# A change to a kernel

A Trainium2 kernel in raw Bass. Each change is traced through the code before it is run; then its result is given, and at the end why.

## The inputs

The reference program's inputs, by name, type and shape:

~~~text
L0_attn_hidden_states: float32 [4, 1024, 256]
L0_attn_Wqa: float32 [256, 192]
L0_attn_Wqb: float32 [192, 2048]
L0_attn_Wkva: float32 [256, 128]
L0_attn_Wkvb: float32 [64, 3072]
L0_attn_Wo: float32 [2048, 256]
L0_ffn_gate_w: float32 [16, 256]
L0_ffn_w_gate_up: float32 [16, 256, 352]
L0_ffn_w_down: float32 [16, 176, 256]
L0_ffn_shared_gate_up: float32 [256, 704]
L0_ffn_shared_down: float32 [352, 256]
~~~

## The kernel

This version passes the check below. Parts that the changes do not touch are left out, as marked.

~~~python
from collections import namedtuple
from contextlib import ExitStack
import numpy as np
import concourse.bass as bass
from concourse import mybir
ALU = mybir.AluOpType
ACT = mybir.ActivationFunctionType
AX_X = mybir.AxisListType.X
F32, F16, BF16 = mybir.dt.float32, mybir.dt.float16, mybir.dt.bfloat16
I32, U32 = mybir.dt.int32, mybir.dt.uint32
ds = bass.ds
P = 128
B, S, D = 4, 1024, 256
H, QL, NOPE, ROPE, VD = 16, 192, 64, 64, 128
C = 64
HD = NOPE + ROPE
TB = S // P
NT = B * TB
KD = D // P
NQ = H * HD
E, I_E, TOPK = 16, 176, 2
SI = 2 * I_E
# ... lines 23 to 33 left out
UB = sum(UNITS)
UPRE = [sum(UNITS[:i]) for i in range(TB)]
# ... lines 36 to 46 left out
def units(t):
    return UNITS[t % TB]
def unit_of(t, u):
    return UB * (t // TB) + UPRE[t % TB] + u
def shares_rope(n):
    return n < 2 or n % TB in (2, 3)
def half_unit(t, u):
    return H * (t // TB) + u
LONG = {"lat": (0, 2), "pe0": (1, 2), "pe1": (2, 2), "q0": (3, 2), "q1": (4, 2), "gate": (5, 2), "up": (6, 2), "up_hi": (6, 2),
        "out": (7, 2), "half": (8, 3), "half_hi": (9, 2), "other_hi": (1, 2), "down": (10, 2)}
# ... lines 57 to 65 stand in the diff
def places_in(t):
    return START if t == 0 else SIDE[t % TB]
def due(name, tile, t, k, sub):
    if not has(tile):
        return False
    return (k, sub) == (None, None) if not has(t) else places_in(t)[name] == (k, sub)
def side_jobs():
    order = []
    for t in range(-2, NT + 2):
        jobs = [(name, tile) for name, tile in (("lat", t + 2), ("pe0", t + 2), ("pe1", t + 2), ("q0", t + 2), ("q1", t + 2),
                                                ("gate", t - 2), ("up", t - 2), ("out", t - 1), ("down", t - 2)) if has(tile)]
# ... lines 77 to 82 stand in the diff
SEED = 1597463007.0
SEED_K = SEED - 3 * 2.0 ** 23
A_Q, A_KV, A_O, A_SG, A_SD, A_R, A_GU, A_D = range(8)
class Steps:
    def __init__(self, eng, sem, per, first):
        self.eng, self.sem, self.per, self.first, self.n = eng, sem, per, first, 0
    def do(self, ins, after_wait=None):
        self.n += 1
# ... lines 91 to 95 left out
def build(nc, x, wqaT, wqb_peT, wqb_nopeT, wkva, wkT, wvT, wo, gateT, wgu, wd, wsg, wsd,
# ... lines 97 to 99 left out
    with ctx:
# ... lines 101 to 107 left out
        cos_sb = sb("cos_sb", [P, TB, ROPE], F32)
        sin_sb = sb("sin_sb", [P, TB, ROPE], F32)
# ... lines 110 to 113 left out
        tri16 = sb("tri16", [P, P], F16)
        ones16 = sb("ones16", [P, P], F16)
# ... lines 116 to 120 left out
        weights = sb("weights", [P, sum(sizes)], F16)
        starts = [sum(sizes[:k]) for k in range(len(sizes))]
# ... lines 123 to 133 left out
        f_att, f_root, f_q, f_k, f_out, f_sgh, f_sd, f_guh, f_ed = (fac[:, k:k + 1] for k in range(9))
# ... lines 135 to 157 left out
        ckv = sb("ckv", [P, 2, TB, C], F16)
# ... lines 159 to 167 left out
        x1 = sb("x1", [P, 2, D], F32)
        xs2 = sb("xs2", [P, 2, TOPK, ROW], F16)
        x2T = sb("x2T", [P, 2, KD, P], F16)
        gate = sb("gate", [P, SI], F32)
        hid = sb("hid", [P, SI], F32)
        hs = sb("hs", [P, 2, 3 * P], F16)
        hT = sb("hT", [P, 2, 3, P], F16)
        den = sb("den", [P, D], F32)
# ... lines 176 to 179 left out
        pick = sb("pick", [P, TOPK, E], F32)
        picked = sb("picked", [P, E], F16)
        place_k = sb("place_k", [P, TOPK, E], F32)
        slot_f = sb("slot_f", [P, TOPK], F32)
        slot = sb("slot", [P, 2, TOPK], I32)
        used = sb("used", [P, E], F32)
        dest_f = sb("dest_f", [P, TOPK], F32)
        s_ps = ctx.enter_context(nc.psum_tensor("s_ps", [P, 4, 512], F32))
        t_ps = ctx.enter_context(nc.psum_tensor("t_ps", [P, 2, 512], F32))
        of_ps = ctx.enter_context(nc.psum_tensor("of_ps", [P, 2, 512], F32))
        o_ps, f_ps = of_ps[:, 0, :], of_ps[:, 1, :]
        tt = [t_ps[:, g, :].bitcast(F16) for g in range(2)]
        ot = of_ps[:, 0, :].bitcast(F16)
# ... lines 193 to 199 stand in the diff
                   used_ready pads tab_ready tab_made tab_turned gu_amax gu_red gu_scale split
                   m_xT m_xTs m_gu m_gate m_q m_hid m_hi m_lo m_hT m_hTs m_down m_y
                   passed c_w w_exp c_sum c_y0 c_out dense_in""".split()
        s = namedtuple("Signals", names)(*(sem(n) for n in names))
        w_gu = [sem(f"gate_up_in{k}") for k in range(KD)]
        xin = [sem(f"x_in{k}") for k in range(XS)]
        k_in = [sem(f"keys_in{k}") for k in range(KS)]
        k0_in = sem("first_keys_in")
# ... lines 208 to 236 left out
        SPLITS = [
# ... lines 238 to 246 left out
        SPLIT_AT = {at_: slice(FIRST + a, FIRST + b)
                    for at_, (a, b) in {(1, 0): (0, 1), (1, 1): (1, 2), (1, 2): (2, 3), (1, 3): (3, 4), (2, 0): (4, 6)}.items()}
# ... lines 249 to 257 left out
        PIECES = [(ga[:, n * PIECE:(n + 1) * PIECE], P) for n in range(GU_PIECES)]
# ... lines 259 to 307 left out
        first_e = sb("first_e", [P, E], F32)
        w_s, w_t = xn[:, 0:NT], xn[:, NT:2 * NT]
        w_k = xn[:, 2 * NT:4 * NT].rearrange("p (t k) -> p t k", k=TOPK)
        early_pe = [qT[:, k, :, :].rearrange("p a n -> p (a n)").bitcast(F32)[:, 0:NPE].rearrange("p (h r) -> p h r", r=ROPE)
                    for k in range(2)]
        early_qs = pT[:, :, :, :, :].rearrange("p a b g n -> p (a b g n)").rearrange("p (s h d) -> p s h d", s=2, h=H)
        def qs_of(n):
            return early_qs if n == 1 else qs
        def pe_of(n):
# ... lines 317 to 328 stand in the diff
        @block.sync
        def _(sp):
            def load(dst, src, done):
                sp.dma_start(dst, src).then_inc(done, 16)
            load(r_nopeT[0:NOPE], wqb_nopeT[0:NOPE], s.w_k)
            load(r_wkT, wkT, s.w_k)
            load(r_wqaT[:, 0, :], wqaT[0:P, :], s.w_a)
            load(r_wqaT[0:QLB, 1, :], wqaT[P:QL, :], s.w_a)
# ... lines 337 to 342 left out
            def store_dense(q):
                sp.wait_ge(s.dense_done, q + 1)
                sp.dma_start(dense[q * P:(q + 1) * P, :], den[:, :]).then_inc(stored[q % 2], 16)
            def load_x(m):
                sp.wait_ge(s.ln1_done, 2 * (m - XS + 1))
                sp.dma_start(x_sb[:, m % XS, :], x[m * P:(m + 1) * P, :]).then_inc(xin[m % XS], 16)
            def load_residual(p):
                if has(p - 2):
                    sp.wait_ge(s.dense_done, p - 1)
                sp.dma_start(x1[:, p % 2, :], x[p * P:(p + 1) * P, :]).then_inc(x1_in[p % 2], 16)
            def turn_x(m):
                sp.wait_ge(s.ln1_done, 2 * (m + 1))
                if has(m - 3):
                    sp.wait_ge(s.side_made, JOB["q1", m - 3] + 1)
                sp.dma_start_transpose(xT[:, m % 3].rearrange("p a k n -> p (a k) n"), xs[:, :]).then_inc(s.xT_in, 16)
            def turn_x2(p):
                sp.wait_ge(s.ln2_done, 2 * (p + 1))
                if has(p - 1):
                    sp.wait_ge(s.side_made, JOB["up", p - 1] + 1)
                sp.dma_start_transpose(x2T[:, :, :, :].rearrange("p a k n -> p (a k) n"),
                                       xs2[:, p % 2, 0, 0:2 * D]).then_inc(s.x2T_in, 16)
            def turn_queries(n):
                sp.wait_ge(s.rope_done, n + 1)
                for name in ("q0", "q1"):
                    sp.wait_ge(*released(name, n))
                if has(n - 2):
                    sp.wait_ge(s.s_made, 2 * (unit_of(n - 2, units(n - 2) - 1) + 1))
                sp.dma_start_transpose(qT[:, n % 2].rearrange("p s (h n) -> p (s h) n", n=P),
                                       qs_of(n).rearrange("p s h d -> p (s h d)")).then_inc(q_in[n % 2], 16)
            def turn_keys(n):
                sp.wait_ge(s.rope_done, n + 1)
                i = n % TB
                if i == 0 and has(n - TB):
                    sp.wait_ge(s.s_made, 2 * unit_of(n - TB + 1, 0))
# ... lines 377 to 384 left out
            def turn_output(p, hh):
                sp.wait_ge(s.lo_o, 2 * p + hh + 1)
                if has(p - 1):
                    sp.wait_ge(s.side_made, JOB["out", p - 1] + 1)
                sp.dma_start_transpose(oT[:, hh], os_[:, :, :].rearrange("p a n -> p (a n)")).then_inc(s.oT_in, 16)
            def turn_hidden(q):
                sp.wait_ge(s.lo_h, q + 1)
                if has(q - 1):
                    sp.wait_ge(s.side_made, JOB["down", q - 1] + 1)
                sp.dma_start_transpose(hT[:, :, :, :].rearrange("p a k n -> p (a k) n"),
                                       hs[:, :, :].rearrange("p a n -> p (a n)")).then_inc(s.hT_in, 16)
            def section(t):
                n, p, q, m = t + 2, t - 1, t - 2, t + 4
                i = t % TB if has(t) else None
# ... lines 399 to 430 left out
                if i == TB - 1 and has(t + 1):
                    turn_keys(t + 1)
                    turn_first_keys(t + 1)
                if has(n) and i >= 4:
                    if n % TB > 0:
# ... lines 436 to 470 left out
            sp.wait_ge(s.s_made, 2 * unit_of(NT - 1, units(NT - 1)))
# ... lines 472 to 519 left out
        def norm(eng, n, p, between=None):
# ... lines 521 to 523 left out
            st_ = Steps(eng, s.ln_s, LN_STEPS, lambda per, k: per * n + k)
            eng.wait_ge(s.stats, n + 1)
            st_.do(eng.tensor_scalar(var, ln_mv[:, k0:k1, 1], EPS, None, ALU.add))
            st_.do(eng.tensor_scalar(y.bitcast(I32), var.bitcast(I32), -0.5, SEED, ALU.mult, ALU.add))
            for _ in range(NEWTON):
                st_.do(eng.tensor_tensor(u, y, var, ALU.mult))
                st_.do(eng.tensor_tensor(u, u, y, ALU.mult))
                st_.do(eng.tensor_scalar(u, u, -0.5, 1.5, ALU.mult, ALU.add))
# ... lines 532 to 535 left out
            if has(p):
# ... lines 537 to 539 left out
                parts.append((1, x1[:, p % 2, :], row[:, 0:D], row[:, D:2 * D], p, s.ln2_done))
            if has(n):
                if n > 0:
                    eng.wait_ge(s.xT_in, 16 * n)
                parts.append((0, x_sb[:, n % XS, :], xs[:, 0:D], xs[:, D:2 * D], n, s.ln1_done))
# ... lines 545 to 551 left out
            eng.sem_inc(s.normed, 1)
        def rope_cos(n):
            return cos_sb[:, n % TB, :].unsqueeze(1).broadcast_to([P, H + 1, ROPE])
        @block.tensor
        def _(pe_):
            def mm(o, a, b, start, stop):
                return pe_.matmul(o, a, b, start=start, stop=stop)
            def busy(o, ones_, count):
                for _ in range(count):
                    mm(o, ones_[:, 0:P], ones_, True, True)
            def busy_id(o, count):
                for _ in range(count):
                    mm(o, id16[:, :], id16[:, :].unsqueeze(1).broadcast_to([P, 4, P]), True, True)
# ... lines 565 to 567 left out
            for h in range(H // 2):
                bank, at_ = h // 4, (h % 4) * 2 * C
                mm(of_ps[:, bank, at_:at_ + 2 * C], r_nopeT[:, h, 0:P], r_wkT[:, h, :], True, True)
                last = mm(t_ps[0:QLB, bank, at_:at_ + 2 * C], r_nopeT[:, h, P:QL], r_wkT[:, h, :], True, True)
            last.then_inc(s.qb_made, 1)
            pe_.wait_ge(s.w_a, 16 * 4)
            for m in range(KD):
                for n, c in enumerate(WQ_ORDER):
# ... lines 576 to 581 left out
                    mm(s_ps[:, c, :], r_wqaT[:, 0, m * P:(m + 1) * P], src[:, 0, cc], True, False)
                    mm(s_ps[:, c, :], r_wqaT[0:QLB, 1, m * P:(m + 1) * P], src[0:QLB, 1, cc], False,
                       True).then_inc(s.wq_made, 1)
            def fold_out(first, last):
                pe_.wait_ge(s.w_o, 16 * 2)
                for pair in range(first, last):
                    if pair >= 2:
                        pe_.wait_ge(s.wo_copied, pair - 1)
                    for h in range(4 * pair, 4 * pair + 4):
                        made = mm(t_ps[h % 2 * C:(h % 2 + 1) * C, pair % 2, h % 4 // 2 * D:][:, 0:D], r_wvT[:, h, :], r_wo[:, h, :],
                                  True, True)
                    made.then_inc(s.wo_made, 1)
            def split_product(o, lhs, rhs, done):
                n = len(done)
                first = True
                for k in done:
                    for a, b in ((0, 0), (0, 1), (1, 0)):
                        last = mm(o, lhs(a, k), rhs(b, k), first, k == done[-1] and a == 1)
# ... lines 600 to 607 stand in the diff
                    if use > 0:
                        pe_.wait_ge(first_free[k], use)
                else:
                    side_bank(name, n)
                pe_.wait_ge(s.xT_in, 16 * (n + 1))
                split_product(bank_of(name, n)[:, 0:w], lambda a, k: xT[:, n % 3, a, k, :], lambda b, k: wq[:, b, k, c0:c0 + w],
                              list(range(KD))).then_inc(s.side_made, 1)
            def latent(n):
                project(n, "lat", NQ, 2 * C)
            def gates(q):
                side_bank("gate", q)
# ... lines 619 to 621 left out
                split_product(f_ps[:, SI:SI + E], lambda a, k: x2T[:, a, k, :], lambda b, k: wr_sb[:, b, k, :], list(range(KD)))
                split_product(f_ps[:, 0:SI], lambda a, k: x2T[:, a, k, :], lambda b, k: wsg_sb[:, b, k, 0:SI],
                              list(range(KD))).then_inc(s.side_made, 1)
            def ups(q):
                side_bank("up", q)
                split_product(f_ps[:, 0:SI], lambda a, k: x2T[:, a, k, :], lambda b, k: wsg_sb[:, b, k, SI:2 * SI],
                              list(range(KD))).then_inc(s.side_made, 1)
            def out_projection(p):
                if p == 0:
                    pe_.wait_ge(s.lo_made, FIRST + 2)
                side_bank("out", p)
                pe_.wait_ge(s.oT_in, 32 * (p + 1))
                n = H // 4
                split_product(f_ps[:, 0:D], lambda a, k: oT[:, k // n, n * a + k % n, :], lambda b, k: wout[:, b, k, :],
                              list(range(H // 2))).then_inc(s.side_made, 1)
# ... lines 637 to 648 stand in the diff
                if due("lat", n, t, k, sub):
                    latent(n)
                if due("pe0", n, t, k, sub):
                    project(n, "pe0", H * NOPE, 512)
                if due("pe1", n, t, k, sub):
                    project(n, "pe1", H * NOPE + 512, 512)
                if due("q0", n, t, k, sub):
                    project(n, "q0", 0, 512)
                if due("q1", n, t, k, sub):
                    project(n, "q1", 512, 512)
                if due("gate", q, t, k, sub):
                    gates(q)
                if due("up", q, t, k, sub):
# ... lines 662 to 664 left out
                if due("down", q, t, k, sub):
                    down(q)
            def scores(t, u, h):
                i = t % TB
                G, par, L = GROUP[i], u % 2, (i + 1) * P
                if u == 0 and h == 0:
                    pe_.wait_ge(q_in[t % 2], 16 * (t // 2 + 1))
                    pe_.wait_ge(k_in[t % KS], 16 * (t // KS + 1))
                    if i == 1:
                        pe_.wait_ge(k0_in, 16 * (t // TB + 1))
                for g, j0, j1 in halves(i)[h]:
                    base = 1024 * par + s_off(i, g)
                    c0, c1 = j0 * P, j1 * P
                    for a, b in ((0, 0), (0, 1), (1, 0)):
                        last = mm(s_flat[:, base + c0:base + c1], qT[:, t % 2, a, (u * G + g) * P:(u * G + g + 1) * P],
                                  kT[:, b, c0:c1] if i else k0T[:, b, c0:c1], a + b == 0, a == 1 and c1 < L)
                    if c1 == L:
                        last = mm(s_flat[:, base + L - P:base + L], idbf[:, :], maskbf[:, :], False, True)
                last.then_inc(s.s_made, 1)
            def scores_ahead(t, k, h):
                if k + 2 < units(t):
                    scores(t, k + 2, h)
                elif has(t + 1):
                    scores(t + 1, k + 2 - units(t), h)
# ... lines 689 to 692 left out
            def turn(t, u, h):
                i, g_ = t % TB, unit_of(t, u)
# ... lines 695 to 698 left out
                for c, (g, j) in enumerate(half_tiles(i, h)):
                    last = pe_.transpose(t_ps[:, h, c * P:(c + 1) * P],
                                         probs[:, u % 2, g * L + j * P:g * L + (j + 1) * P], id32[:, :])
                last.then_inc(s.p_made, 1)
            def values(t, u):
                i, g_ = t % TB, unit_of(t, u)
                G, U = GROUP[i], units(t)
                if u == 0:
# ... lines 707 to 712 stand in the diff
                        head = (u * G + g) % (H // 2)
                        for a, b in ((0, 0), (0, 1), (1, 0)):
                            last = mm(o_ps[:, head * C:(head + 1) * C], pT[:, u % 2, a, h, c * P:(c + 1) * P], ckv[:, b, j, :],
# ... lines 716 to 722 stand in the diff
                last.then_inc(s.tab_turned, 1)
            def values_behind(t, k):
                if k > 0:
                    values(t, k - 1)
                elif has(t - 1):
                    values(t - 1, units(t - 1) - 1)
            def section(t):
                if not has(t):
# ... lines 731 to 733 left out
                for k in range(units(t)):
# ... lines 735 to 743 left out
                    if (t, k) == (NT - 1, 13):
                        turn_table(1, ("down", NT - 3))
                side(t, units(t), 0)
# ... lines 747 to 749 left out
            pe_.transpose(f_ps[0:2, 0:P], amax[:, 0:2], id32[:, :]).then_inc(s.amax_turned, 1)
            pe_.wait_ge(s.amax_spread, 1)
            mm(f_ps[:, P:P + 2], ones_r[:, :], diag_w[:, :], True, True).then_inc(s.amax_turned, 1)
            busy_id(s_ps[:, 1, :], 10)
            columns = {"pe0": H * NOPE, "pe1": H * NOPE + 512, "q0": 0, "q1": 512}
            for n in range(2):
# ... lines 756 to 758 left out
                for k, name in enumerate(FIRST_JOBS[1:]):
                    if n == 0:
                        pe_.wait_ge(s.lo_made, k + 2)
                    if (n, name) == (0, "pe1"):
# ... lines 763 to 772 left out
            values(NT - 1, units(NT - 1) - 1)
# ... lines 774 to 782 left out
            def expert_up(n, par, e):
                pe_.wait_ge(s.m_xTs, n + 1)
                split_product(s_ps[:, par, 0:2 * I_E], lambda a, k: xgT[:, par, a, k, :],
# ... lines 786 to 794 left out
            def expert_down(n, par, e):
# ... lines 796 to 798 left out
                split_product(s_ps[:, 2 + par, 0:D], lambda a, k: m_hT_sb[:, a, k, :],
# ... lines 800 to 815 left out
            pe_.wait_ge(s.o_ready, 2 * NT)
            for n in range(EARLY):
# ... lines 818 to 827 left out
                if n == 2:
                    down(NT - 2)
# ... lines 830 to 833 left out
                if n == 14:
                    down(NT - 1)
                if n == 18:
                    turn_table(2, ("down", NT - 1))
# ... lines 838 to 857 left out
        def _(act):
# ... lines 859 to 881 left out
            def hi_parts(splits):
                for raw, hi, lo, rows, col in splits:
                    act.activation(hi[0:rows], raw[0:rows], ACT.Copy, scale=winv[0:rows, col:col + 1]).then_inc(s.hi_made, 1)
# ... lines 885 to 891 left out
            def latent_copies(n):
                act.wait_ge(s.side_made, JOB["lat", n] + 1)
                if n > 1:
                    act.wait_ge(s.rope_done, n)
                if n >= KS:
                    act.wait_ge(k_in[n % KS], 16 * (n // KS))
                    if (n - KS) % TB == 0:
                        act.wait_ge(k0_in, 16 * ((n - KS) // TB + 1))
                    act.wait_ge(s.ckv_ready, n - KS + 1)
                bank = bank_of("lat", n)
                scaled(pe_of(n)[:, H, :], bank[:, C:2 * C], f_k)
                scaled(ks_sb[:, n % KS, 0, 0:C], bank[:, 0:C], f_k).then_inc(s.hi_q, 1)
            def rope_copy(n, g):
                act.wait_ge(s.side_made, JOB[f"pe{g}", n] + 1)
                if n > 1 and g == 0:
                    act.wait_ge(s.rope_done, n)
                scaled(pe_of(n)[:, 8 * g:8 * g + 8, :], bank_of(f"pe{g}", n).rearrange("p (h r) -> p h r", r=ROPE),
                       f_q).then_inc(released(f"pe{g}", n)[0], 1)
            def query_hi(n, g):
                act.wait_ge(s.side_made, JOB[f"q{g}", n] + 1)
                if n > 1 and g == 0:
                    act.wait_ge(q_in[(n - 1) % 2], 16 * ((n - 1) // 2 + 1))
                scaled(qs_of(n)[:, 0, 8 * g:8 * g + 8, 0:NOPE], bank_of(f"q{g}", n).rearrange("p (h r) -> p h r", r=NOPE),
                       f_q).then_inc(s.hi_q, 1)
            def rope_hi(n):
                act.wait_ge(s.rot_s, 3 * n + 2)
                copy(ks_sb[:, n % KS, 0, C:HD], pe_of(n)[:, H, :])
                copy(qs_of(n)[:, 0, :, NOPE:HD], pe_of(n)[:, 0:H, :]).then_inc(s.rot_s, 1)
            def gate_act(q):
# ... lines 921 to 927 stand in the diff
            def out_hi(p, hh):
                act.wait_ge(s.o_ready, 2 * p + hh + 1)
                if 2 * p + hh > 0:
                    act.wait_ge(s.oT_in, 16 * (2 * p + hh))
                copy(os_[:, 0, :], o_sb[:, :]).then_inc(s.hi_o, 1)
            def side(t, k=None, sub=None):
                n, p, q = t + 2, t - 1, t - 2
                if due("lat", n, t, k, sub):
                    latent_copies(n)
                if due("pe0", n, t, k, sub):
                    rope_copy(n, 0)
                if due("pe1", n, t, k, sub):
                    rope_copy(n, 1)
                if due("q0", n, t, k, sub):
                    query_hi(n, 0)
                if due("q1", n, t, k, sub):
                    query_hi(n, 1)
                if due("gate", q, t, k, sub):
# ... lines 946 to 954 left out
            def exps(t, u, h):
                i, par, g_ = t % TB, u % 2, unit_of(t, u)
# ... lines 957 to 970 left out
            def exps_ahead(t, k, h):
                if k + 1 < units(t):
# ... lines 973 to 975 left out
            def prob_hi(t, u, h):
# ... lines 977 to 981 left out
                w = P * len(half_tiles(t % TB, h))
# ... lines 983 to 995 left out
            def section(t):
                for k in range(units(t)):
# ... lines 998 to 1010 left out
                side(t, units(t), 0)
# ... lines 1012 to 1064 left out
            for n in range(EARLY):
# ... lines 1066 to 1070 left out
                if n == 22:
                    for par in range(2):
                        act.wait_ge(stored[par], 16 * NT // 2)
                    act.wait_ge(s.side_made, JOB["down", NT - 1] + 1)
# ... lines 1075 to 1091 left out
        def _(dve):
# ... lines 1093 to 1098 left out
            def constants():
# ... lines 1100 to 1103 left out
                dve.tensor_copy(tri16[:, :], probs[:, 0, 0:P])
                dve.memset(ones16[:, :], 1.0)
                dve.memset(ones_r[:, :], 1.0)
                dve.memset(hs[:, :, :], 0.0)
                dve.tensor_scalar(iota_k_sb[:, :], iota_k_sb[:, :], float(P - 1), None, ALU.add)
# ... lines 1109 to 1112 left out
                dve.tensor_scalar(used[:, :], iota_e_sb[:, :], float(LIST), None, ALU.mult)
# ... lines 1114 to 1122 left out
            def lo_parts(first, last):
                for k in range(first, last):
                    raw, hi, lo, rows, col = SPLITS[k]
                    dve.wait_ge(s.hi_made, k + 1)
                    dve.scalar_tensor_tensor(lo[0:rows], raw[0:rows], winv[0:rows, col:col + 1], hi[0:rows],
                                             ALU.mult, ALU.subtract).then_inc(s.lo_made, 1)
            def first_weights():
# ... lines 1130 to 1132 left out
                others = {5: (r_wsg, A_SG), 6: (r_wsd, A_SD), 7: (r_wr, A_R)}
                for n in range(8):
# ... lines 1135 to 1138 left out
                    if n in others:
                        if n == 5:
                            dve.wait_ge(s.w_b, 16 * 4)
                        raw, col = others[n]
# ... lines 1143 to 1150 left out
                link(dve.tensor_reduce(top_w[:, :], f_ps[0:2, 0:P], AX_X, ALU.max))
                dve.tensor_scalar(diag_w[:, :], id32[0:2, 0:2], top_w[:, 0:1], None, ALU.mult).then_inc(s.amax_spread, 1)
                dve.wait_ge(s.amax_turned, 2)
                scales(slice(0, 2), f_ps[:, P:P + 2])
                dve.sem_inc(s.scales, 1)
                link(dve.tensor_scalar(f_att, wamp[:, A_Q:A_Q + 1], wamp[:, A_KV:A_KV + 1], HD ** -0.5, ALU.mult, ALU.mult))
                link(dve.tensor_scalar(f_root.bitcast(I32), f_att.bitcast(I32), -0.5, SEED_K, ALU.mult, ALU.add))
# ... lines 1158 to 1168 left out
            def other_scales():
# ... lines 1170 to 1173 left out
                link(dve.tensor_scalar(f_sd, wamp[:, A_SG:A_SG + 1], wamp[:, A_SG:A_SG + 1], 0.5 / HSCALE, ALU.mult, ALU.mult))
                link(dve.tensor_scalar(f_sd, f_sd, wamp[:, A_SD:A_SD + 1], None, ALU.mult))
                dve.sem_inc(s.scales, 1)
            def expert_magnitudes(first, last):
# ... lines 1178 to 1182 left out
                for n in range(first, last):
                    src, rows = PIECES[n]
                    ins = largest(amax_e[0:rows, n:n + 1], src)
# ... lines 1186 to 1197 left out
            def latent_lo(n):
                dve.wait_ge(s.hi_q, 3 * n + 1)
                dve.scalar_tensor_tensor(ks_sb[:, n % KS, 1, 0:C], bank_of("lat", n)[:, 0:C], f_k, ks_sb[:, n % KS, 0, 0:C],
                                         ALU.mult, ALU.subtract).then_inc(released("lat", n)[0], 1)
            def latent_copy(n):
                dve.wait_ge(*released("lat", n))
                dve.scalar_tensor_tensor(ckv[:, :, n % TB, :], ks_sb[:, n % KS, :, 0:C], 1.0, ks_sb[:, n % KS, :, 0:C], ALU.mult,
                                         ALU.max).then_inc(s.ckv_ready, 1)
            def query_lo(n, g):
                dve.wait_ge(s.hi_q, 3 * n + 2 + g)
                hs_ = slice(8 * g, 8 * g + 8)
                q = qs_of(n)
                dve.scalar_tensor_tensor(q[:, 1, hs_, 0:NOPE], bank_of(f"q{g}", n).rearrange("p (h r) -> p h r", r=NOPE), f_q,
                                         q[:, 0, hs_, 0:NOPE], ALU.mult, ALU.subtract).then_inc(released(f"q{g}", n)[0], 1)
            def rope_sum(n):
                dve.wait_ge(s.rope_s, 6 * n + 6)
                pe_n = pe_of(n)
                dve.tensor_tensor(pe_n, pe_n, rope_cos(n), ALU.mult).then_inc(s.rot_s, 1)
                dve.wait_ge(s.rot_s, 3 * n + 1)
                dve.tensor_tensor(pe_n, pe_n, rot2, ALU.add).then_inc(s.rot_s, 1)
            def rope_lo(n):
                dve.wait_ge(s.rot_s, 3 * n + 3)
                dve.tensor_tensor(ks_sb[:, n % KS, 1, C:HD], pe_of(n)[:, H, :], ks_sb[:, n % KS, 0, C:HD], ALU.subtract)
                q = qs_of(n)
                dve.tensor_tensor(q[:, 1, :, NOPE:HD], pe_of(n)[:, 0:H, :], q[:, 0, :, NOPE:HD], ALU.subtract).then_inc(s.rope_done, 1)
            def out_norm(p, hh):
                U = units(p)
# ... lines 1225 to 1230 left out
                dve.tensor_tensor(o_sb[:, :].rearrange("p (h c) -> p h c", c=C), o_ps.rearrange("p (h c) -> p h c", c=C),
                                  rsum[:, :].unsqueeze(2).broadcast_to([P, H // 2, C]), ALU.mult).then_inc(s.o_ready, 1)
# ... lines 1233 to 1235 left out
            def residual(p):
                dve.wait_ge(s.side_made, JOB["out", p] + 1)
                dve.wait_ge(x1_in[p % 2], 16 * (p // 2 + 1))
                dve.scalar_tensor_tensor(x1[:, p % 2, :], f_ps[:, 0:D], f_out, x1[:, p % 2, :],
                                         ALU.mult, ALU.add).then_inc(s.side_free, 1)
            def means(n, p):
                if n > 0:
                    dve.wait_ge(s.normed, n)
                if has(n):
# ... lines 1245 to 1251 stand in the diff
                if has(n):
                    last = dve.bn_aggr(ln_mv[:, 0, :], ln_st[:, 0, 0:6])
                if has(p):
                    last = dve.bn_aggr(ln_mv[:, 1, :], ln_st[:, 1, 0:6])
                last.then_inc(s.stats, 1)
            def gate_hidden(q):
                dve.wait_ge(s.gate_done, q + 1)
                dve.tensor_scalar(lg_all[:, q, :], f_ps[:, SI:SI + E], wamp[:, A_R:A_R + 1], None, ALU.mult).then_inc(s.lg_done, 1)
                if q > 0:
                    dve.wait_ge(s.lo_h, q)
                dve.scalar_tensor_tensor(hid[:, :], gate[:, :], 1.0, f_ps[:, 0:SI], ALU.add, ALU.mult).then_inc(s.side_free, 1)
            def router(q):
                dve.wait_ge(s.lg_done, q + 1)
                dve.max(top_all[:, q, :], lg_all[:, q, :]).then_inc(s.top_s, 1)
                if q > 0:
                    dve.wait_ge(s.mask_ready, q)
                dve.wait_ge(s.top_s, q + 1)
                dve.max_index(top_ix[:, :], top_all[:, q, :], lg_all[:, q, :]).then_inc(s.ix_ready, 1)
            def up_hidden(q):
                dve.wait_ge(s.side_made, JOB["up", q] + 1)
# ... lines 1272 to 1298 stand in the diff
                if due("q1", n, t, k, sub):
                    query_lo(n, 1)
                if due("gate", q, t, k, sub):
                    gate_hidden(q)
                    router(q)
                if shares_rope(n) and due("rope_sum", n, t, k, sub):
                    rope_sum(n)
                if due("up", q, t, k, sub):
                    up_hidden(q)
                if shares_rope(n) and due("rope_lo", n, t, k, sub):
# ... lines 1309 to 1316 stand in the diff
                    out_lo(p, 1)
                if due("half", t, t, k, sub):
                    out_norm(t, 0)
                if due("out", p, t, k, sub):
                    residual(p)
                    means(t + 4, p)
                if t == 0 and (k, sub) == (1, 3):
                    means(4, -1)
                if due("down", q, t, k, sub):
                    places(q)
            def maxima(t, u):
                i, par, g_ = t % TB, u % 2, unit_of(t, u)
# ... lines 1329 to 1333 left out
            def half_maxima(t, u):
                i, par, g_ = t % TB, u % 2, unit_of(t, u)
                G = GROUP[i]
                for h in range(2):
                    dve.wait_ge(s.s_made, 2 * g_ + h + 1)
                    bank = s_ps[:, 2 * par + h, :]
                    if G == 1:
                        _, j0, j1 = halves(i)[h][0]
                        last = dve.tensor_reduce(smax[:, par, h:h + 1], bank[:, 0:(j1 - j0) * P], AX_X, ALU.max, negate=True)
                    else:
                        n = G // 2
                        view = bank.rearrange("p (g n) -> p g n", g=n)[:, :, 0:(i + 1) * P]
# ... lines 1346 to 1352 left out
            def unit_maxima(t, u):
                if SPLIT_MAX[t % TB] and units(t) > 2:
# ... lines 1355 to 1357 left out
            def maxima_ahead(t, k):
                if k + 2 < units(t):
                    unit_maxima(t, k + 2)
                elif has(t + 1):
                    unit_maxima(t + 1, k + 2 - units(t))
            def prob_lo(t, u, h):
                w = P * len(half_tiles(t % TB, h))
# ... lines 1365 to 1371 left out
            latent_copy(0)
# ... lines 1373 to 1376 left out
            latent_copy(1)
# ... lines 1378 to 1383 left out
            dve.sem_inc(s.side_free, 2 * len(FIRST_JOBS))
# ... lines 1385 to 1398 left out
            def full_blocks():
                link(dve.scalar_tensor_tensor(cnt[:, :], iota_e_sb[:, :], -float(LIST), used[:, :], ALU.mult, ALU.add))
                link(dve.tensor_tensor(cmp_k[:, :, :], cnt[:, :].unsqueeze(2).broadcast_to([P, E, NT]),
                                       iota_k_sb[:, :].unsqueeze(1).broadcast_to([P, E, NT]), ALU.is_gt))
                link(dve.tensor_reduce(tiles_e[:, :], cmp_k[:, :, :], AX_X, ALU.add))
            def block_of_slot():
                link(dve.tensor_scalar(ge[:, :], ends[:, :], iota_p_sb[:, 0:1], None, ALU.is_le))
                dve.tensor_reduce(t_exp, ge[:, :], AX_X, ALU.add)
                link(dve.tensor_tensor_reduce(jumped[:, :], ge[:, :], jump[:, :], 1.0, 0.0, ALU.mult, ALU.add, t_row))
            def early_blocks():
                dve.wait_ge(s.normed, NT)
                dve.wait_ge(s.slot_s, 2 * (NT - 2))
                full_blocks()
            def early_table():
                link(dve.tensor_tensor_scan(ends[:, :], ones_e[:, :], tiles_e[:, :], 0.0, ALU.mult, ALU.add))
                link(dve.tensor_scalar(jump[:, :], tiles_e[:, :], -float(P), float(LIST), ALU.mult, ALU.add))
            def early_slots():
                block_of_slot()
                link(dve.scalar_tensor_tensor(t_row, iota_p_sb[:, 0:1], float(P), t_row, ALU.mult, ALU.add))
                dve.sem_inc(s.tab_made, 1)
            def taken_blocks():
                link(dve.tensor_tensor(taken[:, :], tiles_e[:, :], ends[:, :], ALU.subtract))
                link(dve.tensor_scalar(taken[:, :], taken[:, :], float(EARLY), 0.0, ALU.add, ALU.max))
                link(dve.tensor_tensor(taken[:, :], taken[:, :], tiles_e[:, :], ALU.min))
                dve.tensor_tensor(steps_e[:, 0:E - 1], taken[:, 1:E], taken[:, 0:E - 1], ALU.subtract)
                dve.tensor_tensor(base_p[:, :], taken[:, 0:1], iota_p_sb[:, 0:1], ALU.add)
                link(dve.tensor_scalar(steps_e[:, E - 1:E], taken[:, E - 1:E], -1.0, None, ALU.mult))
                link(dve.tensor_scalar(steps_e[:, :], steps_e[:, :], float(P), float(LIST), ALU.mult, ALU.add))
            def later_blocks():
                full_blocks()
                dve.scalar_tensor_tensor(tab[0:1, 0, FULL:NMT], tiles_e[0:1, :], float(P), first_e[0:1, :], ALU.mult, ALU.add)
                dve.tensor_copy(tab[0:1, 1, FULL:NMT], iota_e_sb[0:1, :])
                link(dve.tensor_tensor(left_e[:, :], tiles_e[:, :], taken[:, :], ALU.subtract))
                link(dve.tensor_tensor_scan(ends[:, :], ones_e[:, :], left_e[:, :], 0.0, ALU.mult, ALU.add))
                link(dve.scalar_tensor_tensor(jump[:, :], left_e[:, :], -float(P), steps_e[:, :], ALU.mult, ALU.add))
            def later_table():
                block_of_slot()
                link(dve.scalar_tensor_tensor(t_row, base_p[:, :], float(P), t_row, ALU.mult, ALU.add))
# ... lines 1437 to 1439 left out
            def store_table(k, first, last):
                dve.wait_ge(s.tab_turned, k)
                link(dve.tensor_copy(tab[:, :, first:last], f_ps[0:1, 0:2 * P].rearrange("p (a n) -> p a n", a=2)[:, :, 0:last - first]))
                dve.sem_inc(s.tab_ready, 1)
            def section(t):
                for k in range(units(t)):
# ... lines 1446 to 1465 left out
                side(t, units(t), 0)
# ... lines 1467 to 1469 left out
            def expert_product(n, par):
                dve.wait_ge(s.m_gate, n + 1)
                dve.scalar_tensor_tensor(m_m[:, :], m_g[:, :], 1.0, s_ps[:, par, 0:I_E], ALU.add, ALU.mult).then_inc(s.m_q, 1)
# ... lines 1473 to 1531 left out
            link(dve.tensor_reduce(w_s[:, :], w_e[:, :, :], AX_X, ALU.add))
# ... lines 1533 to 1535 left out
            def add_result(j, k):
                for c in range(CT):
                    tile = j * CT + c
                    last = dve.scalar_tensor_tensor(dense_sb[:, tile, :], c_in[j % CB][:, k, c, :], w_k[:, tile, k:k + 1],
                                                    dense_sb[:, tile, :], ALU.mult, ALU.add)
# ... lines 1541 to 1549 left out
        def _(pool):
# ... lines 1551 to 1562 left out
                    gu, d = (w[:, k, one].rearrange("p e s j -> p s (e j)") for w in (wgu_sb, wd_sb))
                    pool.tensor_tensor(gu_w, raw, winv[:, A_GU:A_GU + 1].broadcast_to([P, 2 * I_E]), ALU.mult)
                    step(3 * k + 1, pool.tensor_tensor(d_w[0:KE], raw_d, winv[0:KE, A_D:A_D + 1].broadcast_to([KE, D]), ALU.mult))
                    pool.tensor_copy(gu[:, 0, :], gu_w)
                    step(3 * k + 2, pool.tensor_copy(d[0:KE, 0, :], d_w[0:KE]))
                    pool.tensor_tensor(gu[:, 1, :], gu_w, gu[:, 0, :], ALU.subtract)
                    step(3 * k + 3, pool.tensor_tensor(d[0:KE, 1, :], d_w[0:KE], d[0:KE, 0, :], ALU.subtract))
            EXPERTS_IN = {14: [0], 15: [1, 2], 20: [3], 21: [4, 5], 22: [6, 7], 23: [8, 9], 28: [10], 29: [11, 12], 30: [13, 14, 15]}
            def experts_in(t):
# ... lines 1572 to 1582 stand in the diff
                    sin_b = sin_sb[:, n % TB, k:ROPE:2].unsqueeze(1).broadcast_to([P, H + 1, ROPE // 2])
                    st_.do(pool.tensor_tensor(rot2[:, :, k:ROPE:2], pe_of(n)[:, :, 1 - k:ROPE:2], sin_b, ALU.mult))
                if shares_rope(n):
                    pool.sem_inc(s.rope_s, 4)
                    return
                pool.sem_inc(s.rot_s, 3)
                st_.do(pool.tensor_tensor(pe, pe, rope_cos(n), ALU.mult))
                st_.do(pool.tensor_tensor(pe, pe, rot2, ALU.add))
                pool.wait_ge(q_in[(n - 1) % 2], 16 * ((n - 1) // 2 + 1))
# ... lines 1592 to 1594 left out
                pool.tensor_tensor(qs[:, 1, :, NOPE:HD], pe[:, 0:H, :], qs[:, 0, :, NOPE:HD], ALU.subtract).then_inc(s.rope_done, 1)
# ... lines 1596 to 1601 left out
            def picks(q):
# ... lines 1603 to 1605 left out
                for k in range(TOPK):
                    st_.do(pool.tensor_scalar(pick[:, k, :], iota_e_sb[:, :], ixf[:, k:k + 1], None, ALU.is_equal))
                pool.tensor_tensor(picked[:, :], pick[:, 0, :], pick[:, 1, :], ALU.add).then_inc(s.mask_ready, 1)
            def expert_rows(p):
                row = xs2[:, p % 2]
                pool.tensor_copy(row[:, 1, 0:2 * D], row[:, 0, 0:2 * D])
                pool.tensor_copy(row[:, :, 2 * D:ROW].bitcast(I32).rearrange("p k o -> p (k o)"), dest_f[:, :]).then_inc(s.row_s, 1)
                pool.wait_ge(s.row_s, 2 * p + 1)
                pool.tensor_scalar(dest_f[:, :], dest_f[:, :], 1.0, None, ALU.add).then_inc(s.row_s, 1)
# ... lines 1615 to 1621 stand in the diff
                pool.wait_ge(s.slot_done, q + 1)
                for k in range(TOPK):
                    pool.indirect_dma_start(lists, bass.IndirectOffsetOnAxis(slot[:, par, k:k + 1], 0), xs2[:, par, k, :],
                                            None).then_inc(scattered[par], 16)
            norm(pool, 0, -1)
            norm(pool, 1, -1)
            norm(pool, 2, -1)
            def section(t):
                n, p, q = t + 2, t - 1, t - 2
                i = t % TB if has(t) else None
# ... lines 1632 to 1692 left out
def kernel(**inputs):
# ... lines 1694 to 1696 left out
    g = {n: np.asarray(a) for n, a in inputs.items()}
# ... lines 1698 to 1709 left out
    arrays = {
# ... lines 1711 to 1723 left out
        "cos_t": tr(cos.reshape(TB, P, ROPE), 1, 0, 2),
        "sin_t": tr(sin.reshape(TB, P, ROPE), 1, 0, 2),
# ... lines 1726 to 1734 left out
    aps = [nc.dram_tensor(n, a.shape, mb.dt.from_np(a.dtype), kind="ExternalInput").ap() for n, a in arrays.items()]
# ... lines 1736 to 1739 left out
~~~

## The check

Each version is built for the chip and then run in the instruction-level simulator with its race detector on. The run must end, and the outputs must be finite and agree with the reference within bounds. A version can fail by a data race, a semaphore race, a deadlock, NaN or inf, wrong values, a read of memory that it has not written, or a refusal by the build. The simulator fills memory that was never written with NaN and refuses most reads of bytes that still belong to an earlier tile.

## Change 1, to the kernel above

~~~diff
--- before.py
+++ after.py
@@ -57,9 +57,9 @@
 MIDDLE = {"lat": (0, 1), "pe0": (0, 2), "pe1": (0, 3), "q0": (1, 2), "q1": (2, 2), "gate": (3, 2), "up": (4, 2), "up_hi": (4, 3), "half": (4, 3),
           "half_hi": (5, 2), "other_hi": (1, 2), "out": (5, 2), "down": (7, 2)}
 THIRD = {**MIDDLE, "lat": (0, 2), "pe0": (1, 1), "pe1": (1, 3), "q0": (2, 1), "q1": (2, 3)}
-SECOND = {"lat": (0, 3), "pe0": (1, 1), "half_lo": (1, 1), "pe1": (1, 3), "gate": (2, 0), "up": (2, 1), "out": (2, 2), "q0": (2, 3), "q1": (3, 1),
+SECOND = {"lat": (0, 3), "pe0": (1, 1), "half_lo": (1, 1), "pe1": (1, 2), "gate": (2, 0), "up": (2, 1), "out": (2, 2), "q0": (2, 3), "q1": (3, 1),
           "rope_sum": (3, 0), "half": (3, 0), "half_hi": (3, 1), "rope_hi": (3, 2), "rope_lo": (3, 3), "down": (4, 0), "up_hi": (2, 1), "other_hi": (1, 0)}
-FIRST_TILE = {"gate": (0, 0), "up": (0, 1), "pe0": (0, 2), "pe1": (0, 3), "lat": (1, 0), "q0": (1, 1), "q1": (1, 2), "out": (1, 3),
+FIRST_TILE = {"gate": (0, 0), "up": (0, 1), "lat": (0, 2), "pe0": (0, 3), "pe1": (1, 0), "q0": (1, 1), "q1": (1, 2), "out": (1, 3),
               "rope_sum": (1, 2), "rope_hi": (1, 3), "half": (1, 3), "half_hi": (2, 0), "rope_lo": (2, 0), "down": (2, 0), "up_hi": (0, 1), "other_hi": (1, 0)}
 START = {**FIRST_TILE, "pe0": (0, 0), "pe1": (0, 1), "lat": (0, 2)}
 SIDE = [FIRST_TILE, SECOND, THIRD, MIDDLE, LONG, LONG, LONG, LONG]
@@ -77,6 +77,13 @@
         order += sorted(jobs, key=lambda job: places_in(t)[job[0]]) if has(t) else jobs
     return {job: k for k, job in enumerate(order)}
 JOB = side_jobs()
+AHEAD = {"lat": -2, "pe0": -2, "pe1": -2, "q0": -2, "q1": -2, "gate": 2, "up": 2, "out": 1, "down": 2}
+OTHER_JOBS = [("pe1", "down"), ("pe0", "q1")]
+def in_other(name, n):
+    t = n + AHEAD[name]
+    return 0 < t < NT and t % TB < 2 and name in OTHER_JOBS[t % TB]
+def turn_of(name, n):
+    return sum(1 for job, k in JOB.items() if k < JOB[name, n] and in_other(*job) == in_other(name, n))
 FIRST_JOBS = ["lat", "pe0", "pe1", "q0", "q1"]
 def first_use(name, n):
     return divmod(5 * n + FIRST_JOBS.index(name), 4)
@@ -193,7 +200,7 @@
         s_flat = s_ps[:, :, :].rearrange("p a n -> p (a n)")
         names = """c_in w_k w_a w_o w_kv w_b filled c_ready qb_made qb_copied wq_made wq_copied wo_made wo_copied prep
                    amax_ready amax_turned amax_spread amax_reduced scales hi_made lo_made w_d
-                   stat_s stats ln_s normed row_s ln1_done xT_in side_made side_free hi_q rope_s rot_s rope_done ckv_ready
+                   stat_s stats ln_s normed row_s ln1_done xT_in side_made side_free other_free hi_q rope_s rot_s rope_done ckv_ready
                    s_made half_maxs max_ready exp_done p_made hi_p lo_p pv_made
                    o_evs o_ready hi_o lo_o oT_in ln2_done x2T_in gate_done hi_h lo_h hT_in
                    lg_done top_s ix_ready pick_s mask_ready slot_s slot_done dense_done
@@ -317,12 +324,14 @@
             return early_pe[n] if n < 2 else pe
         early_banks = [f_ps, o_ps, t_ps[:, 0, :], t_ps[:, 1, :]]
         def bank_of(name, n):
-            return early_banks[first_use(name, n)[1]] if n < 2 else f_ps
+            if name in FIRST_JOBS and n < 2:
+                return early_banks[first_use(name, n)[1]]
+            return o_ps if in_other(name, n) else f_ps
         def released(name, n):
-            if n < 2:
+            if name in FIRST_JOBS and n < 2:
                 use, k = first_use(name, n)
                 return first_free[k], use + 1
-            return s.side_free, JOB[name, n] + 1
+            return (s.other_free if in_other(name, n) else s.side_free), turn_of(name, n) + 1
         def own_wait(eng):
             eng.sem_inc(s.passed, 1)
         block = ctx.enter_context(nc.Block())
@@ -600,8 +609,15 @@
                         first = False
                 return last
             def side_bank(name, tile):
-                if JOB[name, tile] > 0:
-                    pe_.wait_ge(s.side_free, JOB[name, tile])
+                if in_other(name, tile):
+                    if turn_of(name, tile) > 0:
+                        pe_.wait_ge(s.other_free, turn_of(name, tile))
+                    side_bank.others += 1
+                    t = tile + AHEAD[name]
+                    pe_.wait_ge(s.o_ready, 2 * t + (places_in(t)[name] > (units(t) // 2, 3)))
+                else:
+                    pe_.wait_ge(s.side_free, turn_of(name, tile))
+            side_bank.others = 0
             def project(n, name, c0, w):
                 if n < 2:
                     use, k = first_use(name, n)
@@ -637,12 +653,13 @@
             def down(q):
                 side_bank("down", q)
                 pe_.wait_ge(s.mask_ready, q + 1)
-                mm(f_ps[:, D:D + E], tri16[:, :], picked[:, :], True, True)
-                mm(f_ps[:, D + E:D + 2 * E], ones16[:, :], picked[:, :], True, True)
+                bank = bank_of("down", q)
+                mm(bank[:, D:D + E], tri16[:, :], picked[:, :], True, True)
+                mm(bank[:, D + E:D + 2 * E], ones16[:, :], picked[:, :], True, True)
                 pe_.wait_ge(s.hT_in, 16 * (q + 1))
                 def rows(k):
                     return min(P, SI - k * P)
-                split_product(f_ps[:, 0:D], lambda a, k: hT[0:rows(k), a, k, :],
+                split_product(bank[:, 0:D], lambda a, k: hT[0:rows(k), a, k, :],
                               lambda b, k: wsd_sb[0:rows(k), b, k, :], list(range(3))).then_inc(s.side_made, 1)
             def side(t, k=None, sub=None):
                 n, p, q = t + 2, t - 1, t - 2
@@ -707,6 +724,8 @@
                     pe_.wait_ge(s.ckv_ready, t + 1)
                 if u % (U // 2) == 0 and 2 * t + u // (U // 2) > 0:
                     pe_.wait_ge(s.o_ready, 2 * t + u // (U // 2))
+                    if side_bank.others:
+                        pe_.wait_ge(s.other_free, side_bank.others)
                 for h in range(2):
                     pe_.wait_ge(s.lo_p, 2 * g_ + h + 1)
                     for c, (g, j) in enumerate(half_tiles(i, h)):
@@ -716,7 +735,7 @@
                                       j == 0 and a + b == 0, j == i and a == 1)
                 last.then_inc(s.pv_made, 1)
             def turn_table(k, job):
-                pe_.wait_ge(s.side_free, JOB[job] + 1)
+                pe_.wait_ge(*released(*job))
                 pe_.wait_ge(s.tab_made, k)
                 for a in range(2):
                     last = pe_.transpose(f_ps[0:1, a * P:(a + 1) * P], t_tab[:, a:a + 1], id32[:, :])
@@ -921,7 +940,7 @@
                 act.wait_ge(s.side_made, JOB["gate", q] + 1)
                 act.activation(gate[:, :], f_ps[:, 0:SI], ACT.Tanh, scale=f_sgh).then_inc(s.gate_done, 1)
             def hidden_hi(q):
-                act.wait_ge(s.side_free, JOB["up", q] + 1)
+                act.wait_ge(*released("up", q))
                 if q > 0:
                     act.wait_ge(s.hT_in, 16 * q)
                 copy(hs[:, 0, 0:SI], hid[:, :]).then_inc(s.hi_h, 1)
@@ -1245,7 +1264,7 @@
                     dve.wait_ge(xin[n % XS], 16 * (n // XS + 1))
                     last = dve.bn_stats(ln_st[:, 0, 0:6], x_sb[:, n % XS, :])
                 if has(p):
-                    dve.wait_ge(s.side_free, JOB["out", p] + 1)
+                    dve.wait_ge(*released("out", p))
                     last = dve.bn_stats(ln_st[:, 1, 0:6], x1[:, p % 2, :])
                 last.then_inc(s.stat_s, 1)
                 dve.wait_ge(s.stat_s, n + 1)
@@ -1272,27 +1291,28 @@
                 dve.scalar_tensor_tensor(hid[:, :], hid[:, :], HSCALE, f_ps[:, 0:SI], ALU.mult, ALU.mult).then_inc(s.side_free, 1)
             def places(q):
                 dve.wait_ge(s.side_made, JOB["down", q] + 1)
-                dve.tensor_tensor(f_ps[:, D + 2 * E:D + 3 * E], f_ps[:, D:D + E], used[:, :], ALU.add).then_inc(s.slot_s, 1)
-                dve.tensor_tensor(used[:, :], used[:, :], f_ps[:, D + E:D + 2 * E], ALU.add).then_inc(s.slot_s, 1)
+                bank = bank_of("down", q)
+                dve.tensor_tensor(bank[:, D + 2 * E:D + 3 * E], bank[:, D:D + E], used[:, :], ALU.add).then_inc(s.slot_s, 1)
+                dve.tensor_tensor(used[:, :], used[:, :], bank[:, D + E:D + 2 * E], ALU.add).then_inc(s.slot_s, 1)
                 if q == NT - 1:
                     dve.wait_ge(s.slot_s, 2 * q + 2)
                     dve.tensor_copy(free_i[:, :], used[0:1, :]).then_inc(s.used_ready, 1)
                 if has(q - 1):
                     dve.wait_ge(stored[(q - 1) % 2], 16 * ((q - 1) // 2 + 1))
-                dve.scalar_tensor_tensor(den[:, :], f_ps[:, 0:D], f_sd, x1[:, q % 2, :], ALU.mult,
+                dve.scalar_tensor_tensor(den[:, :], bank[:, 0:D], f_sd, x1[:, q % 2, :], ALU.mult,
                                          ALU.add).then_inc(s.dense_done, 1)
                 dve.wait_ge(s.slot_s, 2 * q + 1)
                 if q > 0:
                     dve.wait_ge(s.slot_done, q)
                 for k in range(TOPK):
-                    last = dve.tensor_tensor_reduce(place_k[:, k, :], f_ps[:, D + 2 * E:D + 3 * E], pick[:, k, :], 1.0, 0.0,
+                    last = dve.tensor_tensor_reduce(place_k[:, k, :], bank[:, D + 2 * E:D + 3 * E], pick[:, k, :], 1.0, 0.0,
                                                     ALU.mult, ALU.add, slot_f[:, k:k + 1])
-                last.then_inc(s.side_free, 1)
+                last.then_inc(released("down", q)[0], 1)
             def side(t, k=None, sub=None):
                 n, p, q = t + 2, t - 1, t - 2
                 if due("lat", n, t, k, sub):
                     latent_lo(n)
-                    if n % TB > 1:
+                    if n % TB > 2 or n == 2:
                         latent_copy(n)
                 if due("q0", n, t, k, sub):
                     query_lo(n, 0)
@@ -1309,8 +1329,8 @@
                     rope_lo(n)
                 if t % TB == 0 and has(p) and (k, sub) == (0, 3):
                     dve.wait_ge(s.pv_made, unit_of(t, 0))
-                    latent_copy(t)
-                    latent_copy(t + 1)
+                    for k_ in range(3):
+                        latent_copy(t + k_)
                 if has(p) and (k, sub) == (0, 3):
                     out_norm(p, 1)
                 if t % TB == 1 and due("half_lo", t, t, k, sub):
@@ -1572,11 +1592,8 @@
                 return EXPERTS_IN.get(t, [])
             def rope(n):
                 st_ = Steps(pool, s.rope_s, 6, lambda per, k: per * n + k)
-                if n < 2:
-                    for name in ("lat", "pe0", "pe1"):
-                        pool.wait_ge(*released(name, n))
-                else:
-                    pool.wait_ge(s.side_free, max(JOB["pe1", n], JOB["lat", n]) + 1)
+                for name in ("lat", "pe0", "pe1"):
+                    pool.wait_ge(*released(name, n))
                 if n == 1:
                     pool.wait_ge(s.rot_s, 2)
                 for k in range(2):
@@ -1615,7 +1632,7 @@
                 pool.wait_ge(s.row_s, 2 * p + 2)
             def scatter(q):
                 par = q % 2
-                pool.wait_ge(s.side_free, JOB["down", q] + 1)
+                pool.wait_ge(*released("down", q))
                 if has(q - 2):
                     pool.wait_ge(scattered[par], 16 * TOPK * (q // 2))
                 pool.tensor_copy(slot[:, par, :], slot_f[:, :]).then_inc(s.slot_done, 1)
~~~

### Trace

1. Hunks in order.
 - Schedules: `SECOND` pe1 (1,3)→(1,2). `FIRST_TILE` becomes lat (0,2), pe0 (0,3), pe1 (1,0).
 - New `AHEAD`, `OTHER_JOBS`, `in_other`, `turn_of`.
 - New semaphore `other_free`.
 - `bank_of` and `released` choose `o_ps`/`other_free` for the chosen jobs, else `f_ps`/`side_free`.
 - `side_bank` waits on either semaphore, plus `o_ready`, and counts `others`.
 - `down` and `places` use `bank`.
 - `values` waits for `other_free`.
 - `turn_table`, `hidden_hi`, `means`, `rope`, `scatter` wait through `released`.
 - `latent_copy` of tiles n%8==2 (except 2) moves to the (0,3) block.

2. Which jobs move? NT=32, TB=8. `0 < t < NT and t % TB < 2` gives t=1, 8, 9, 16, 17, 24, 25. At t=1: pe0 and q1 of n=3. At t=8: pe1 of n=10 and down of q=6. At t=9: pe0 and q1 of n=11. The set repeats, 14 jobs in all. Turns run pe0(3)=0, q1(3)=1, pe1(10)=2, down(6)=3, and so on.

3. Are both counters complete? The ten early jobs have t=-2 or -1, so none is in the other set, and `dve.sem_inc(s.side_free, 2 * len(FIRST_JOBS))` gives 10. Lat of n=2 has ten non-other jobs before it and waits for 10. Each later job increments once: pe through `released(f"pe{g}", n)[0]`, q through `released(f"q{g}", n)[0]`, lat likewise, down through `released("down", q)[0]`. Gate, up and out keep a literal `s.side_free`, and they are never in `OTHER_JOBS`. The counts agree.

4. Could different increments meet one wait? ACT releases pe0 and DVE releases q1 on `other_free`. PE runs q1(3) only after `other_free` >= 1, so the increments form a chain. The same chain holds on `side_free`, since every f_ps job waits for its `turn_of`. No two increments of one counter are outstanding together.

5. Does `side_made` still match `JOB`? `JOB` sorts by the places of t, and PE walks the same places. FIRST_TILE: gate (0,0), up (0,1), lat (0,2), pe0 (0,3), pe1 (1,0), q0 (1,1), q1 (1,2), out (1,3), down (2,0). There are no ties. START keeps pe0, pe1, lat at (0,0), (0,1), (0,2). Matmuls complete in program order by the Trainium skill's tensor engine page, so the count identifies the job.

6. Is `o_ps` free when a moved job writes it? The latest places suggest 2 units for tile 0 and 4 for tile 1. At t=8, pe1 at (1,0): (1,0) > (1,3) is false, so the wait is `o_ready` >= 16, which is `out_norm(7,1)` run by DVE at (0,3). Down at (2,0) > (1,3) waits for 17, `out_norm(8,0)` at (1,3). At t=9, pe0 at (1,1) waits for 18; q1 at (3,1) > (2,3) waits for 19, from `half` (3,0). Earlier readers of the bank have therefore finished.

7. Could a running accumulation be overwritten? `values_behind(t, k)` issues `values(t, k-1)` inside unit k; its place among the subs is in lines 735 to 743, left out. Pe1 at (1,0) and pe0 at (1,1) must precede `values(t,0)`, and q1 at (3,1) must precede `values(9,2)`. MIDDLE and LONG put `half` at sub 3 of unit U/2, in agreement with values late in the unit. Down (2,0) follows `values(8,0)` and precedes `values(8,1)`, the first value of section 9. The printed lines contradict none of this order.

8. Does the next accumulation wait for the moved job's readers? `if u % (U // 2) == 0` adds `other_free` >= `side_bank.others`. `values(8,0)` waits for 3 (pe1 copied by ACT), `values(8,1)` for 4 (places done), `values(9,0)` for 5, `values(9,2)` for 6. That closes both the write-after-read and a bank collision on `o_ps`.

9. Does this deadlock? `values(8,1)` needs `places(6)` at DVE (2,0); that needs down, which needs `out_norm(8,0)`, which needs `values(8,0)` — all earlier. `places(6)` also needs `slot_done` 6 from `scatter(5)`, a job of tile 7. `values(9,2)` needs `query_lo` at (3,1), which needs `query_hi` on ACT at (3,1), before that engine's half_hi. No cycle in the printed lines.

10. The moved lat: DVE `latent_lo(10)` at (0,2) needs `latent_copies(10)` on ACT, which waits `ckv_ready` >= 10-KS+1. Copies 8 and 9 come only at DVE (0,3). With KS=2 the need is 9, a cycle; with KS=3 it is 8, met by copy(7) at t=5. KS's definition is left out. Nothing printed shows a value of 2. This remains a risk only.

11. Is the `ckv` block 2 rewrite ordered? The loop runs after `dve.wait_ge(s.pv_made, unit_of(t, 0))`, so tile 7's values have finished. Copies go 2 (inline at t=0, by `n == 2`), 3 to 7, then 8, 9, 10 at t=8, 11 at t=9, in ascending order, as `ckv_ready` t+1 needs. The name `k_` leaves `k` intact for the following tests. Copy(10) waits `released("lat",10)`, already issued at (0,2).

12. Rope: `released` for lat, pe0, pe1 is three waits; pe1(10) is on `other_free` 3, and pe0(11) on 5. The old single maximum would no longer cover both banks. DVE `rope_sum` at (1,2) comes after pe1's copy at (1,0). In `SECOND`, pe1 (1,2) is earlier than `rope_sum` (3,0).

13. Operands: `bank[:, D:D+E]` with `used` has one PSUM input, as has `place_k` with `pick`. D+3E=304 columns stay in one 512-column bank. The last reduce carries the release and is DVE's final read; ACT and DVE queues are strict FIFO by the PSUM page. `bank_of("down", 0)` is `f_ps`, since "down" is not in `FIRST_JOBS`.

14. `turn_table` still uses `f_ps`: its printed jobs are down(29), t=31, and down(31), t=33, neither in the other set, so `side_free` guards them.

15. The riskiest access is a moved job writing `o_ps` between halves; the `o_ready` wait and the `other_free` wait in `values` close it on both sides. The remaining doubts are the hidden order in a unit and KS. The forecast is a pass, with deadlock as the main alternative.

Verdict before the run: it passes the check (chance of passing: 80 in 100).

### Result

The version passed the check. It also gave the right result on a Trainium2 chip.

## Why change 1 passed

A near version failed with a data race:

~~~text
RaceCondition: Single-core race (core 0)
WRITE(ckv) without proper synchronization with prior op READ(ckv) which is PE instruction #3836, but this WRITE is only synchronized with PE instructions through #3827.
Prior Instruction I-6961 :  PE Matmult out=[dt.float32@of_ps_set+448:[[1024, 128], [1, 64]]] in=[dt.float16@ckv_set+128:[[1024, 128], [1, 64]], dt.float16@pT_set+3328:[[4096, 128], [1, 128]]] start_tensor_calc=False stop_tensor_calc=False tile_size=(128, 128) tile_position=(0, 0) 
[cut]
~~~

From that version to this one:

~~~diff
--- before.py
+++ after.py
@@ -1313,5 +1313,5 @@
                 if due("lat", n, t, k, sub):
                     latent_lo(n)
-                    if n % TB > 1:
+                    if n % TB > 2 or n == 2:
                         latent_copy(n)
                 if due("q0", n, t, k, sub):
@@ -1330,6 +1330,6 @@
                 if t % TB == 0 and has(p) and (k, sub) == (0, 3):
                     dve.wait_ge(s.pv_made, unit_of(t, 0))
-                    latent_copy(t)
-                    latent_copy(t + 1)
+                    for k_ in range(3):
+                        latent_copy(t + k_)
                 if has(p) and (k, sub) == (0, 3):
                     out_norm(p, 1)
~~~

The delicate place is `ckv`, which holds one block per `n % TB`. `FIRST_TILE` moves lat from (1, 0) to (0, 2). At t=8 the DVE therefore handles lat of n=10 before `dve.wait_ge(s.pv_made, unit_of(t, 0))` at (0, 3). Block 2 is still needed by the last values of tile 7, which PE issues only during section 8.

This version keeps n=10 out of the inline copy with `if n % TB > 2 or n == 2:`. It writes block 2 in `for k_ in range(3):`, behind that wait. Tile 2 stays inline, because at t=0 `has(p)` is false and block 2 has no earlier reader.

The near version copied inline under `n % TB > 1`. Its message names a Matmult reading `ckv_set+128`: with C=64 that is block 2 of the high half. Its output at `of_ps_set+448` is head 7. The write was ordered only through PE #3827, while the read was #3836. The message does not print the tile; tile 7's last unit against the copy for n=10 is likely.

In the kernel before the change the same inline line was safe because lat at (1, 0) followed the wait at (0, 3) on the DVE. The deciding rule, that a rewrite must wait for the block's last reader, comes from the code and the message. The near version on a chip: not run.

The trace in hindsight. Step 11 decided it: it named the `ckv` block 2 rewrite and the `pv_made` wait that closes it, though step 15 ranked `o_ps` as the riskiest access.

Step 3 is false in "Lat of n=2 has ten non-other jobs before it and waits for 10". `START` puts pe0 at (0, 0) and pe1 at (0, 1) before lat at (0, 2), so lat of n=2 waits for 12; pe0 of n=2 waits for 10.

Step 6 inferred the unit counts. Step 7 rested on the left-out order within a unit, and step 9 on the left-out order of q1 and half_hi on ACT and the left-out place of `scatter`. The pass settles step 10's doubt: with KS=2, `latent_copies(10)` would need `ckv_ready` 9, which comes only after `latent_lo(10)`.

To carry over. When a job moves earlier in a schedule, list the writes it carries along and check that each still comes after the wait that frees its buffer, here the `ckv` copy against the `pv_made` wait at (0, 3).
